# A full cross-network (CIN) recommender tower in raw Bass: indirect embedding gathers, two interaction layers with split-precision matmuls, and a three-layer top network

A Trainium2 kernel in raw Bass, reviewed for correctness before it was run.

## The reference

~~~python
import numpy as np
import jax
import jax.numpy as jnp
def _softmax(x, axis=-1):
    return jax.nn.softmax(x, axis=axis)
def _gelu(x):
    return jax.nn.gelu(x, approximate=True)
def _silu(x):
    return jax.nn.silu(x)
def _sigmoid(x):
    return jax.nn.sigmoid(x)
def _layernorm(x, axis=-1, eps=1e-05):
    m = jnp.mean(x, axis=axis, keepdims=True)
    v = jnp.var(x, axis=axis, keepdims=True)
    return (x - m) / jnp.sqrt(v + eps)
def _scatter_add(tgt, idx, src, axis=0):
    return tgt.at[idx].add(src)
def _segment_sum(src, seg, n):
    return jax.ops.segment_sum(src, seg, n)
kernel_name = 'mk_dlrm_tower_d1_rec_r8_d70751'
def setup_inputs(seed: int=0):
    np.random.seed(seed)
    _w = jnp.asarray
    def _rec_inputs():
        import jax
        import jax.numpy as jnp
        _tk = jax.random.key(seed)
        dense_ctx = jax.random.normal(jax.random.fold_in(_tk, 190), (1024, 16), jnp.float32)
        ids = jnp.stack([jax.random.randint(jax.random.fold_in(_tk, 200 + f), (1024,), 0, v, jnp.int32) for f, v in enumerate([1250, 12500, 125000, 1000, 125000, 1250, 125000, 1250, 125000, 1000, 125000, 1250, 125000, 125000, 1250, 1250, 125000, 1000, 125000, 1000, 12500, 1000, 1000, 125000, 1250, 125000, 125000, 12500, 1250, 1000, 1250, 125000, 125000, 1250, 1250, 1000, 12500, 12500, 1250])], axis=1)
        tbl_0 = 0.05 * jax.random.normal(jax.random.fold_in(_tk, 500 + 0), (1250, 16), jnp.float32)
        tbl_1 = 0.05 * jax.random.normal(jax.random.fold_in(_tk, 500 + 1), (12500, 16), jnp.float32)
        tbl_2 = 0.05 * jax.random.normal(jax.random.fold_in(_tk, 500 + 2), (125000, 16), jnp.float32)
        tbl_3 = 0.05 * jax.random.normal(jax.random.fold_in(_tk, 500 + 3), (1000, 16), jnp.float32)
        tbl_4 = 0.05 * jax.random.normal(jax.random.fold_in(_tk, 500 + 4), (125000, 16), jnp.float32)
        tbl_5 = 0.05 * jax.random.normal(jax.random.fold_in(_tk, 500 + 5), (1250, 16), jnp.float32)
        tbl_6 = 0.05 * jax.random.normal(jax.random.fold_in(_tk, 500 + 6), (125000, 16), jnp.float32)
        tbl_7 = 0.05 * jax.random.normal(jax.random.fold_in(_tk, 500 + 7), (1250, 16), jnp.float32)
        tbl_8 = 0.05 * jax.random.normal(jax.random.fold_in(_tk, 500 + 8), (125000, 16), jnp.float32)
        tbl_9 = 0.05 * jax.random.normal(jax.random.fold_in(_tk, 500 + 9), (1000, 16), jnp.float32)
        tbl_10 = 0.05 * jax.random.normal(jax.random.fold_in(_tk, 500 + 10), (125000, 16), jnp.float32)
        tbl_11 = 0.05 * jax.random.normal(jax.random.fold_in(_tk, 500 + 11), (1250, 16), jnp.float32)
        tbl_12 = 0.05 * jax.random.normal(jax.random.fold_in(_tk, 500 + 12), (125000, 16), jnp.float32)
        tbl_13 = 0.05 * jax.random.normal(jax.random.fold_in(_tk, 500 + 13), (125000, 16), jnp.float32)
        tbl_14 = 0.05 * jax.random.normal(jax.random.fold_in(_tk, 500 + 14), (1250, 16), jnp.float32)
        tbl_15 = 0.05 * jax.random.normal(jax.random.fold_in(_tk, 500 + 15), (1250, 16), jnp.float32)
        tbl_16 = 0.05 * jax.random.normal(jax.random.fold_in(_tk, 500 + 16), (125000, 16), jnp.float32)
        tbl_17 = 0.05 * jax.random.normal(jax.random.fold_in(_tk, 500 + 17), (1000, 16), jnp.float32)
        tbl_18 = 0.05 * jax.random.normal(jax.random.fold_in(_tk, 500 + 18), (125000, 16), jnp.float32)
        tbl_19 = 0.05 * jax.random.normal(jax.random.fold_in(_tk, 500 + 19), (1000, 16), jnp.float32)
        tbl_20 = 0.05 * jax.random.normal(jax.random.fold_in(_tk, 500 + 20), (12500, 16), jnp.float32)
        tbl_21 = 0.05 * jax.random.normal(jax.random.fold_in(_tk, 500 + 21), (1000, 16), jnp.float32)
        tbl_22 = 0.05 * jax.random.normal(jax.random.fold_in(_tk, 500 + 22), (1000, 16), jnp.float32)
        tbl_23 = 0.05 * jax.random.normal(jax.random.fold_in(_tk, 500 + 23), (125000, 16), jnp.float32)
        tbl_24 = 0.05 * jax.random.normal(jax.random.fold_in(_tk, 500 + 24), (1250, 16), jnp.float32)
        tbl_25 = 0.05 * jax.random.normal(jax.random.fold_in(_tk, 500 + 25), (125000, 16), jnp.float32)
        tbl_26 = 0.05 * jax.random.normal(jax.random.fold_in(_tk, 500 + 26), (125000, 16), jnp.float32)
        tbl_27 = 0.05 * jax.random.normal(jax.random.fold_in(_tk, 500 + 27), (12500, 16), jnp.float32)
        tbl_28 = 0.05 * jax.random.normal(jax.random.fold_in(_tk, 500 + 28), (1250, 16), jnp.float32)
        tbl_29 = 0.05 * jax.random.normal(jax.random.fold_in(_tk, 500 + 29), (1000, 16), jnp.float32)
        tbl_30 = 0.05 * jax.random.normal(jax.random.fold_in(_tk, 500 + 30), (1250, 16), jnp.float32)
        tbl_31 = 0.05 * jax.random.normal(jax.random.fold_in(_tk, 500 + 31), (125000, 16), jnp.float32)
        tbl_32 = 0.05 * jax.random.normal(jax.random.fold_in(_tk, 500 + 32), (125000, 16), jnp.float32)
        tbl_33 = 0.05 * jax.random.normal(jax.random.fold_in(_tk, 500 + 33), (1250, 16), jnp.float32)
        tbl_34 = 0.05 * jax.random.normal(jax.random.fold_in(_tk, 500 + 34), (1250, 16), jnp.float32)
        tbl_35 = 0.05 * jax.random.normal(jax.random.fold_in(_tk, 500 + 35), (1000, 16), jnp.float32)
        tbl_36 = 0.05 * jax.random.normal(jax.random.fold_in(_tk, 500 + 36), (12500, 16), jnp.float32)
        tbl_37 = 0.05 * jax.random.normal(jax.random.fold_in(_tk, 500 + 37), (12500, 16), jnp.float32)
        tbl_38 = 0.05 * jax.random.normal(jax.random.fold_in(_tk, 500 + 38), (1250, 16), jnp.float32)
        _rk = jax.random.fold_in(_tk, 7)
        W_top1 = 0.0693375 * jax.random.normal(jax.random.fold_in(_tk, 801), (208, 512), jnp.float32)
        W_top2 = 0.0441942 * jax.random.normal(jax.random.fold_in(_tk, 802), (512, 256), jnp.float32)
        W_top3 = 0.0625 * jax.random.normal(jax.random.fold_in(_tk, 803), (256, 1), jnp.float32)
        b_top1 = jnp.zeros((512,), jnp.float32)
        b_top2 = jnp.zeros((256,), jnp.float32)
        return (dense_ctx, ids, tbl_0, tbl_1, tbl_2, tbl_3, tbl_4, tbl_5, tbl_6, tbl_7, tbl_8, tbl_9, tbl_10, tbl_11, tbl_12, tbl_13, tbl_14, tbl_15, tbl_16, tbl_17, tbl_18, tbl_19, tbl_20, tbl_21, tbl_22, tbl_23, tbl_24, tbl_25, tbl_26, tbl_27, tbl_28, tbl_29, tbl_30, tbl_31, tbl_32, tbl_33, tbl_34, tbl_35, tbl_36, tbl_37, tbl_38, W_top1, b_top1, W_top2, b_top2, W_top3)
    dense_ctx, ids, tbl_0, tbl_1, tbl_2, tbl_3, tbl_4, tbl_5, tbl_6, tbl_7, tbl_8, tbl_9, tbl_10, tbl_11, tbl_12, tbl_13, tbl_14, tbl_15, tbl_16, tbl_17, tbl_18, tbl_19, tbl_20, tbl_21, tbl_22, tbl_23, tbl_24, tbl_25, tbl_26, tbl_27, tbl_28, tbl_29, tbl_30, tbl_31, tbl_32, tbl_33, tbl_34, tbl_35, tbl_36, tbl_37, tbl_38, W_top1, b_top1, W_top2, b_top2, W_top3 = _rec_inputs()
    def _L0_rec_setup():
        import jax, jax.numpy as jnp
        import numpy as np
        key = jax.random.key(seed)
        k1, k2, k3 = jax.random.split(key, 3)
        B, F0, D = (1024, 39, 16)
        L = 128
        hash_x = jax.random.normal(k1, (B, F0, D), dtype=jnp.float32)
        W0 = jax.random.normal(k2, (F0 * F0, L), dtype=jnp.float32) * 0.05
        W1 = jax.random.normal(k3, (F0 * (L // 2), L), dtype=jnp.float32) * 0.05
        return {'hash_x': hash_x, 'W0': W0, 'W1': W1}
    _L0_rec_all = _L0_rec_setup()
    _L0_rec_in = {k: v for k, v in _L0_rec_all.items() if k in ('W0', 'W1')}
    del _L0_rec_all
    return {'dense_ctx': dense_ctx, 'ids': ids, 'tbl_0': tbl_0, 'tbl_1': tbl_1, 'tbl_2': tbl_2, 'tbl_3': tbl_3, 'tbl_4': tbl_4, 'tbl_5': tbl_5, 'tbl_6': tbl_6, 'tbl_7': tbl_7, 'tbl_8': tbl_8, 'tbl_9': tbl_9, 'tbl_10': tbl_10, 'tbl_11': tbl_11, 'tbl_12': tbl_12, 'tbl_13': tbl_13, 'tbl_14': tbl_14, 'tbl_15': tbl_15, 'tbl_16': tbl_16, 'tbl_17': tbl_17, 'tbl_18': tbl_18, 'tbl_19': tbl_19, 'tbl_20': tbl_20, 'tbl_21': tbl_21, 'tbl_22': tbl_22, 'tbl_23': tbl_23, 'tbl_24': tbl_24, 'tbl_25': tbl_25, 'tbl_26': tbl_26, 'tbl_27': tbl_27, 'tbl_28': tbl_28, 'tbl_29': tbl_29, 'tbl_30': tbl_30, 'tbl_31': tbl_31, 'tbl_32': tbl_32, 'tbl_33': tbl_33, 'tbl_34': tbl_34, 'tbl_35': tbl_35, 'tbl_36': tbl_36, 'tbl_37': tbl_37, 'tbl_38': tbl_38, 'W_top1': W_top1, 'b_top1': b_top1, 'W_top2': W_top2, 'b_top2': b_top2, 'W_top3': W_top3, 'L0_rec_W0': _L0_rec_in['W0'], 'L0_rec_W1': _L0_rec_in['W1']}
def reference(dense_ctx, ids, tbl_0, tbl_1, tbl_2, tbl_3, tbl_4, tbl_5, tbl_6, tbl_7, tbl_8, tbl_9, tbl_10, tbl_11, tbl_12, tbl_13, tbl_14, tbl_15, tbl_16, tbl_17, tbl_18, tbl_19, tbl_20, tbl_21, tbl_22, tbl_23, tbl_24, tbl_25, tbl_26, tbl_27, tbl_28, tbl_29, tbl_30, tbl_31, tbl_32, tbl_33, tbl_34, tbl_35, tbl_36, tbl_37, tbl_38, W_top1, b_top1, W_top2, b_top2, W_top3, L0_rec_W0, L0_rec_W1):
    import jax
    import jax.numpy as jnp
    def _L0_rec_ref(hash_x, W0, W1):
        import jax, jax.numpy as jnp
        import numpy as np
        x0 = hash_x
        B, F0, D = x0.shape
        L = W0.shape[1]
        z0 = jnp.einsum('bid,bjd->bdij', x0, x0).reshape(B, D, F0 * F0)
        cur0 = jax.nn.relu(jnp.einsum('bdk,kl->bld', z0, W0))
        next_h, direct0 = jnp.split(cur0, 2, axis=1)
        Fk = next_h.shape[1]
        z1 = jnp.einsum('bid,bjd->bdij', x0, next_h).reshape(B, D, F0 * Fk)
        cur1 = jax.nn.relu(jnp.einsum('bdk,kl->bld', z1, W1))
        result = jnp.concatenate([direct0, cur1], axis=1)
        return jnp.sum(result, axis=-1)
    e = jnp.stack([tbl_0[ids[:, 0]], tbl_1[ids[:, 1]], tbl_2[ids[:, 2]], tbl_3[ids[:, 3]], tbl_4[ids[:, 4]], tbl_5[ids[:, 5]], tbl_6[ids[:, 6]], tbl_7[ids[:, 7]], tbl_8[ids[:, 8]], tbl_9[ids[:, 9]], tbl_10[ids[:, 10]], tbl_11[ids[:, 11]], tbl_12[ids[:, 12]], tbl_13[ids[:, 13]], tbl_14[ids[:, 14]], tbl_15[ids[:, 15]], tbl_16[ids[:, 16]], tbl_17[ids[:, 17]], tbl_18[ids[:, 18]], tbl_19[ids[:, 19]], tbl_20[ids[:, 20]], tbl_21[ids[:, 21]], tbl_22[ids[:, 22]], tbl_23[ids[:, 23]], tbl_24[ids[:, 24]], tbl_25[ids[:, 25]], tbl_26[ids[:, 26]], tbl_27[ids[:, 27]], tbl_28[ids[:, 28]], tbl_29[ids[:, 29]], tbl_30[ids[:, 30]], tbl_31[ids[:, 31]], tbl_32[ids[:, 32]], tbl_33[ids[:, 33]], tbl_34[ids[:, 34]], tbl_35[ids[:, 35]], tbl_36[ids[:, 36]], tbl_37[ids[:, 37]], tbl_38[ids[:, 38]]], axis=1)
    z = _L0_rec_ref(e, L0_rec_W0, L0_rec_W1)
    z = z.reshape(z.shape[0], -1)
    h = jnp.concatenate([z, dense_ctx], axis=1)
    h = jnp.maximum(h @ W_top1 + b_top1, 0.0)
    h = jnp.maximum(h @ W_top2 + b_top2, 0.0)
    y = h @ W_top3
    return y
_drawn_inputs = setup_inputs
def setup_inputs(seed=0):
    import zlib
    import numpy as np
    out = dict(_drawn_inputs(seed))
    spreads = {'b_top1': (0.0, 0.8), 'b_top2': (0.0, 0.449)}
    factors = {'tbl_0': 8.0,
     'tbl_1': 8.0,
     'tbl_2': 8.0,
     'tbl_3': 8.0,
     'tbl_4': 8.0,
     'tbl_5': 8.0,
     'tbl_6': 8.0,
     'tbl_7': 8.0,
     'tbl_8': 8.0,
     'tbl_9': 8.0,
     'tbl_10': 8.0,
     'tbl_11': 8.0,
     'tbl_12': 8.0,
     'tbl_13': 8.0,
     'tbl_14': 8.0,
     'tbl_15': 8.0,
     'tbl_16': 8.0,
     'tbl_17': 8.0,
     'tbl_18': 8.0,
     'tbl_19': 8.0,
     'tbl_20': 8.0,
     'tbl_21': 8.0,
     'tbl_22': 8.0,
     'tbl_23': 8.0,
     'tbl_24': 8.0,
     'tbl_25': 8.0,
     'tbl_26': 8.0,
     'tbl_27': 8.0,
     'tbl_28': 8.0,
     'tbl_29': 8.0,
     'tbl_30': 8.0,
     'tbl_31': 8.0,
     'tbl_32': 8.0,
     'tbl_33': 8.0,
     'tbl_34': 8.0,
     'tbl_35': 8.0,
     'tbl_36': 8.0,
     'tbl_37': 8.0,
     'tbl_38': 8.0,
     'L0_rec_W1': 8.0}
    for name, (base, spread) in spreads.items():
        noise = np.random.default_rng([zlib.crc32(name.encode()), seed]).standard_normal(out[name].shape)
        drawn = base * np.exp(spread * noise) if base else spread * noise
        out[name] = jnp.asarray(drawn.astype(out[name].dtype))
    for name, factor in factors.items():
        out[name] = (out[name] * factor).astype(out[name].dtype)
    return out
~~~

## The kernel

A first version; none has passed the check yet.

The kernel gathers 39 embedding rows per sample. It splits them into three bf16 parts, transposes them, and uses 0/1 selection matmuls to replicate fields over partitions, so that each interaction chunk is one elementwise multiply followed by a matmul. Layer 0 uses the symmetry of the pair products to shrink 39×39 pairs to 20 cyclic shifts. Each product and weight is split into a float32r high part and a low part, and three matmuls recover close to fp32 accuracy. A static event list interleaves layer 1 of one tile with layer 0 of the next. Blocks 1 to 5 run in a hardware loop on each engine, with semaphore targets offset by the trip.

~~~python
from contextlib import ExitStack
import numpy as np
import concourse.bass as bass
from concourse import mybir
ALU = mybir.AluOpType
ACT = mybir.ActivationFunctionType
AX = mybir.AxisListType
F32 = mybir.dt.float32
F32R = mybir.dt.float32r
BF16 = mybir.dt.bfloat16
I32 = mybir.dt.int32
P = 128
BATCH, FIELDS, DIM, MAPS = 1024, 39, 16, 128
NEXT = MAPS // 2
DENSE, TOP1, TOP2 = 16, 512, 256
BLOCKS = BATCH // P
HALVES = 2
TILES = BLOCKS * HALVES
DT = DIM // HALVES
COLS = DT * P
BANK = 512
NB = COLS // BANK
SHIFTS = FIELDS // 2 + 1
REP = 3
ROWS0 = REP * FIELDS
CH0 = -(-SHIFTS // REP)
CH1 = -(-FIELDS // 2)
PARTS = 3
SELS = CH0 + CH1 + 1
SEL_COPY = CH0 + CH1
TILE_EVENTS = "11T11A11" + "01" * CH0 + "1" * (CH1 - 6 - CH0)
LOOK = 5
HEAD_EVENTS = "TA" + "0" * CH0 + "-" * (LOOK + 1)
SUB_LAG = 2
NBUF = 6
RELU_LAG = LOOK
SUM_LAG = RELU_LAG + 2
POOL_SUBS = (13, 10)
GATHERS_ODD = 24
GATHER_SLOTS_ODD, GATHER_SLOTS_EVEN = 27, 18
SPLIT_AT = 21
def plan():
    events = []
    def add(kinds, tile):
        n = {"0": 0, "1": 0}
        for k in kinds:
            c = n.get(k, 0)
            if k in n:
                n[k] += 1
            events.append((k, tile if k == "1" else tile + 1, c))
    add(HEAD_EVENTS, -1)
    for t in range(TILES - 1):
        add(TILE_EVENTS, t)
    add("1" * CH1, TILES - 1)
    return events
def pairs():
    a = -np.ones((ROWS0, CH0), np.int64)
    b = -np.ones((ROWS0, CH0), np.int64)
    for s in range(SHIFTS):
        for f in range(FIELDS):
            g = (f + s) % FIELDS
            a[s % REP * FIELDS + f, s // REP] = f * FIELDS + g
            if s:
                b[s % REP * FIELDS + f, s // REP] = g * FIELDS + f
    return a, b
def selections():
    sel = np.zeros((PARTS, FIELDS, SELS, P), np.float32)
    for s in range(SHIFTS):
        for f in range(FIELDS):
            sel[:, (f + s) % FIELDS, s // REP, s % REP * FIELDS + f] = 1
    for f in range(FIELDS):
        sel[:, f, CH0 + f // 2, f % 2 * NEXT:f % 2 * NEXT + NEXT] = 1
        for r in range(REP):
            sel[:, f, SEL_COPY, r * FIELDS + f] = 1
    return sel.reshape(PARTS * FIELDS, SELS, P)
def build(nc, ids, tables, sel_in, w0a_in, w0b_in, w1_in, dense_in, top1_in, b1_in, top2_in, b2_in, top3_in, eye_in, out):
    events = plan()
    n_ev = len(events)
    head = len(HEAD_EVENTS)
    per_tile = len(TILE_EVENTS)
    per_block = HALVES * per_tile
    tile_at = [head + per_tile * t for t in range(TILES)]
    KR = PARTS * FIELDS
    steps_to, copies_to, dsubs_to, psubs_to, fills_to = [], [], [], [], []
    on_pool = []
    n = [0, 0, 0, 0, 0]
    for e, (kind, tile, c) in enumerate(events):
        step = kind in "01"
        at = (e - head) % per_tile
        par = (e - head) // per_tile % 2
        share = POOL_SUBS[par] if e >= head else CH0 - 3
        total = CH0 + CH1 if e >= head else CH0
        idx = sum(x in "01" for x in (TILE_EVENTS[:at] if e >= head else HEAD_EVENTS[:e]))
        if e >= tile_at[-1]:
            idx = e - tile_at[-1]
        pool = step and (idx * share) % total < share
        on_pool.append(pool)
        n[0] += step
        n[1] += kind in "TA"
        n[2] += step and not pool
        n[3] += pool
        n[4] += kind != "-"
        for k, to in enumerate((steps_to, copies_to, dsubs_to, psubs_to, fills_to)):
            to.append(n[k])
    def per_block_of(to):
        return to[tile_at[4]] - to[tile_at[2]]
    B_FILL, B_STEP, B_COPY = per_block_of(fills_to), per_block_of(steps_to), per_block_of(copies_to)
    B_DSUB, B_PSUB = per_block_of(dsubs_to), per_block_of(psubs_to)
    last0 = {}
    last1 = {}
    for e, (kind, tile, c) in enumerate(events):
        if kind == "0":
            last0[tile] = e
        if kind == "1":
            last1[tile] = e
    first = {}
    for e, (kind, tile, c) in enumerate(events):
        first.setdefault((kind, tile), e)
    with ExitStack() as ctx:
        def sb(name, shape, dt=F32):
            return ctx.enter_context(nc.sbuf_tensor(name, shape, dt))
        def sem(name):
            return ctx.enter_context(nc.semaphore(name))
        ids_now = sb("ids_now", [P, FIELDS], I32)
        rows = sb("rows", [P, FIELDS * DIM])
        rest = sb("rest", [P, DIM, FIELDS])
        parts = sb("parts", [P, DIM, PARTS, FIELDS], BF16)
        xparts = sb("xparts", [KR, 2, COLS], BF16)
        work = sb("work", [P, SELS * P])
        xcopy = work[0:ROWS0, 0:COLS]
        hid = sb("hid", [P, 2, COLS])
        direct = work[:, COLS:2 * COLS]
        cur = work[:, 2 * COLS:3 * COLS]
        z = sb("z", [P, NBUF, COLS])
        zh = sb("zh", [P, NBUF, COLS], F32R)
        zl = sb("zl", [P, NBUF, COLS], F32R)
        wh = sb("wh", [P, CH0 + CH1, MAPS], F32R)
        wl = sb("wl", [P, CH0 + CH1, MAPS], F32R)
        sel = sb("sel", [KR, SELS, P], BF16)
        eye = sb("eye", [P, P], BF16)
        part_d = sb("part_d", [P, 2, P])
        part_c = sb("part_c", [P, 2, P])
        feat_c = sb("feat_c", [P, BATCH])
        feat_d = sb("feat_d", [P, BATCH])
        top1 = sb("top1", [P, 2, TOP1])
        top2 = sb("top2", [P, TOP1 // P, TOP2])
        top3 = sb("top3", [P, TOP2 // P])
        b1 = sb("b1", [P, TOP1 // P])
        b2 = sb("b2", [P, TOP2 // P])
        y_row = sb("y_row", [1, BATCH])
        stage_w1 = z[:, 0:3, :].rearrange("p a c -> p (a c)")[:, 0:CH1 * MAPS]
        stage_w0a = z[:, 3, 0:CH0 * MAPS]
        stage_w0b = z[:, 4, 0:CH0 * MAPS]
        stage_sel = work[0:KR, :]
        stage_eye = z[:, 5, 0:P]
        act1 = z[:, 0:TOP1 // P, :]
        act2 = z[:, TOP1 // P:TOP1 // P + TOP2 // P, :]
        psum = ctx.enter_context(nc.psum_tensor("psum", [P, 8, BANK], F32))
        slot = [psum[:, NB * s:NB * s + NB, :] for s in range(2)]
        acc = [psum[:, 4 + NB * s:4 + NB * s + NB, :] for s in range(2)]
        ids_loaded = sem("ids_loaded")
        w_loaded = sem("w_loaded")
        sel_loaded = sem("sel_loaded")
        top_loaded = sem("top_loaded")
        gathered = sem("gathered")
        split = sem("split")
        setup_v = sem("setup_v")
        w_ready = sem("w_ready")
        sel_ready = sem("sel_ready")
        filled = sem("filled")
        copied = sem("copied")
        multiplied = sem("multiplied")
        rounded = sem("rounded")
        low_v = sem("low_v")
        low_p = sem("low_p")
        summed = sem("summed")
        hid_ready = sem("hid_ready")
        direct_ready = sem("direct_ready")
        cur_ready = sem("cur_ready")
        direct_used = sem("direct_used")
        cur_used = sem("cur_used")
        feats = sem("feats")
        top1_mm = sem("top1_mm")
        top1_act = sem("top1_act")
        top2_mm = sem("top2_mm")
        top2_act = sem("top2_act")
        top3_mm = sem("top3_mm")
        y_ready = sem("y_ready")
        stored = sem("stored")
        block = ctx.enter_context(nc.Block())
        loop_from, loop_to = 1, BLOCKS - 2
        def timeline(engine, slots_of, before=None):
            for e in range(-LOOK, tile_at[2]):
                slots_of(e, 0)
            with engine.Fori(0, loop_to - loop_from) as i:
                for e in range(tile_at[2], tile_at[4]):
                    slots_of(e, i)
            for e in range(tile_at[2 * loop_to], n_ev + SUM_LAG + 4):
                slots_of(e, 0)
        def ev(e):
            return events[e] if 0 <= e < n_ev else (None, None, None)
        def block_of(e):
            t = -1 if e < head else min((e - head) // per_tile, TILES - 1)
            at = e if e < head else e - tile_at[t]
            return t % 2, at, (t - t % 2) // 2
        @block.sync
        def _(sp):
            def load_ids(b):
                sp.dma_start(ids_now[:], ids[b]).then_inc(ids_loaded, 16)
            load_ids(0)
            sp.dma_start(stage_sel, sel_in).then_inc(sel_loaded, 16)
            sp.dma_start(stage_eye, eye_in).then_inc(sel_loaded, 16)
            sp.dma_start(stage_w0a[0:ROWS0], w0a_in).then_inc(w_loaded, 16)
            sp.dma_start(stage_w0b[0:ROWS0], w0b_in).then_inc(w_loaded, 16)
            sp.dma_start(stage_w1, w1_in).then_inc(w_loaded, 16)
            sp.dma_start(top1[:], top1_in).then_inc(top_loaded, 16)
            sp.dma_start(top2[:], top2_in).then_inc(top_loaded, 16)
            sp.dma_start(top3[:], top3_in).then_inc(top_loaded, 16)
            sp.dma_start(b1[:], b1_in).then_inc(top_loaded, 16)
            sp.dma_start(b2[:], b2_in).then_inc(top_loaded, 16)
            sp.wait_ge(setup_v, 1)
            sp.dma_start(feat_d[0:DENSE, :], dense_in).then_inc(top_loaded, 16)
            with sp.Fori(1, BLOCKS) as b:
                sp.wait_ge(gathered, b * (16 * FIELDS))
                sp.dma_start(ids_now[:], ids[bass.ds(b, 1)].rearrange("a p f -> (a p) f")).then_inc(ids_loaded, 16)
            sp.wait_ge(y_ready, NB)
            sp.dma_start(out, y_row[:]).then_inc(stored, 16)
            sp.wait_ge(stored, 16)
        @block.gpsimd
        def _(pool):
            def gather(f):
                pool.indirect_dma_start(rows[:, f * DIM:(f + 1) * DIM], None, tables[f],
                                        bass.IndirectOffsetOnAxis(ap=ids_now[:, f:f + 1], axis=0)).then_inc(gathered, 16)
            def slots_of(e, i):
                odd, at, b = block_of(e)
                if e < 0:
                    return
                slots, lo, hi, blk = ((GATHER_SLOTS_ODD, 0, GATHERS_ODD, b + 2) if odd else
                                      (GATHER_SLOTS_EVEN, GATHERS_ODD, FIELDS, b + 1))
                start = 1
                if e < head:
                    slots, start = head - 1, 0
                if odd and at == start and blk < BLOCKS:
                    pool.wait_ge(ids_loaded, 16 * (blk + 1) + i * 16)
                    pool.wait_ge(split, 4 * blk - 2 + i * 4)
                s = e - 1
                if 0 <= s < n_ev and on_pool[s]:
                    k = (steps_to[s] - 1) % NBUF
                    r = ROWS0 if events[s][0] == "0" else P
                    pool.wait_ge(rounded, steps_to[s] + i * B_STEP)
                    pool.tensor_tensor(zl[0:r, k, :], z[0:r, k, :], zh[0:r, k, :].bitcast(F32),
                                       ALU.subtract).then_inc(low_p, 1)
                if blk < BLOCKS and start <= at < start + slots:
                    n = at - start
                    for f in range(lo + (hi - lo) * n // slots, lo + (hi - lo) * (n + 1) // slots):
                        gather(f)
            pool.wait_ge(ids_loaded, 16)
            for f in range(FIELDS):
                gather(f)
            timeline(pool, slots_of)
        @block.vector
        def _(dve):
            rows_df = rows[:].rearrange("p (f d) -> p d f", d=DIM)
            def split_rows(n, b, i):
                if n == 0:
                    dve.wait_ge(gathered, 16 * FIELDS * (b + 1) + i * (16 * FIELDS))
                    if b > 0:
                        dve.wait_ge(filled, fills_to[first["T", 2 * b - 1]] + i * B_FILL)
                else:
                    dve.wait_ge(split, 4 * b + n + i * 4)
                if n == 0:
                    ins = dve.tensor_copy(parts[:, :, 0, :], rows_df)
                elif n == 1:
                    ins = dve.tensor_tensor(rest[:], rows_df, parts[:, :, 0, :], ALU.subtract)
                elif n == 2:
                    ins = dve.tensor_copy(parts[:, :, 1, :], rest[:])
                else:
                    ins = dve.tensor_tensor(parts[:, :, 2, :], rest[:], parts[:, :, 1, :], ALU.subtract)
                ins.then_inc(split, 1)
            def multiply(e, i):
                kind, tile, c = events[e]
                k = (steps_to[e] - 1) % NBUF
                if steps_to[e] > NBUF:
                    o = max(x for x in range(e) if steps_to[x] == steps_to[e] - NBUF and events[x][0] in "01")
                    if on_pool[o]:
                        dve.wait_ge(low_p, psubs_to[o] + i * B_PSUB)
                    else:
                        dve.wait_ge(low_v, dsubs_to[o] + i * B_DSUB)
                if kind == "0":
                    if c == 0:
                        dve.wait_ge(copied, copies_to[first["A", tile]] + i * B_COPY)
                    dve.wait_ge(filled, fills_to[e] + i * B_FILL)
                    src, other, to = slot[e % 2][0:ROWS0], xcopy, z[0:ROWS0, k, :]
                else:
                    if c == 0:
                        dve.wait_ge(hid_ready, tile + 1 + i * HALVES)
                    dve.wait_ge(filled, fills_to[e] + i * B_FILL)
                    src, other, to = slot[e % 2], hid[:, tile % 2, :], z[:, k, :]
                dve.tensor_tensor(to, src.rearrange("p a b -> p (a b)"), other, ALU.mult).then_inc(multiplied, 1)
            def low(e, i):
                k = (steps_to[e] - 1) % NBUF
                r = ROWS0 if events[e][0] == "0" else P
                dve.wait_ge(rounded, steps_to[e] + i * B_STEP)
                dve.tensor_tensor(zl[0:r, k, :], z[0:r, k, :], zh[0:r, k, :].bitcast(F32), ALU.subtract).then_inc(low_v, 1)
            def sum_dims(src, part, feat, lo, tile, i, ready, used, n):
                dve.wait_ge(ready, tile + 1 + i * HALVES)
                if tile >= 2:
                    dve.wait_ge(feats, 2 * (tile // 2 - 1) + n + 1 + i * 2)
                dve.tensor_reduce(part[lo:P, tile % 2, :], src[lo:P, :].rearrange("p (d b) -> p b d", d=DT),
                                  AX.X, ALU.add).then_inc(used, 1)
                if tile % 2:
                    dve.wait_ge(used, tile + 1 + i * HALVES)
                    at = tile // 2 * P
                    to = feat[lo:P, at:at + P] if isinstance(i, int) else feat[lo:P, bass.ds(at + i * P, P)]
                    dve.tensor_tensor(to, part[lo:P, 0, :], part[lo:P, 1, :], ALU.add).then_inc(feats, 1)
            def slots_of(e, i):
                odd, at, b = block_of(e)
                if 0 <= e < n_ev and events[e][0] in "01":
                    multiply(e, i)
                s = e - SUB_LAG
                if 0 <= s < n_ev and events[s][0] in "01" and not on_pool[s]:
                    low(s, i)
                if e >= head and not odd and b + 1 < BLOCKS and SPLIT_AT <= at < SPLIT_AT + 4:
                    split_rows(at - SPLIT_AT, b + 1, i)
                for tile, last in last0.items():
                    if last + SUM_LAG == e:
                        sum_dims(direct, part_d, feat_d, NEXT, tile, i, direct_ready, direct_used, 0)
                for tile, last in last1.items():
                    if last + SUM_LAG == e:
                        sum_dims(cur, part_c, feat_c, 0, tile, i, cur_ready, cur_used, 1)
            dve.memset(feat_d[0:NEXT, :], 0.0).then_inc(setup_v, 1)
            split_rows(0, 0, 0)
            split_rows(1, 0, 0)
            split_rows(2, 0, 0)
            split_rows(3, 0, 0)
            dve.wait_ge(sel_loaded, 32)
            dve.tensor_copy(sel[:].rearrange("p s m -> p (s m)"), stage_sel)
            dve.tensor_copy(eye[:], stage_eye).then_inc(sel_ready, 1)
            dve.wait_ge(w_loaded, 48)
            w0h = wh[0:ROWS0, 0:CH0, :].rearrange("p c m -> p (c m)")
            w0l = wl[0:ROWS0, 0:CH0, :].rearrange("p c m -> p (c m)")
            w1h = wh[:, CH0:CH0 + CH1, :].rearrange("p c m -> p (c m)")
            w1l = wl[:, CH0:CH0 + CH1, :].rearrange("p c m -> p (c m)")
            dve.tensor_tensor(stage_w0a[0:ROWS0], stage_w0a[0:ROWS0], stage_w0b[0:ROWS0], ALU.add).then_inc(setup_v, 1)
            dve.wait_ge(setup_v, 2)
            dve.tensor_copy(w0h, stage_w0a[0:ROWS0])
            dve.tensor_copy(w1h, stage_w1).then_inc(setup_v, 1)
            dve.wait_ge(setup_v, 3)
            dve.tensor_tensor(w0l, stage_w0a[0:ROWS0], w0h.bitcast(F32), ALU.subtract)
            dve.tensor_tensor(w1l, stage_w1, w1h.bitcast(F32), ALU.subtract).then_inc(w_ready, 1)
            dve.wait_ge(w_ready, 1)
            timeline(dve, slots_of)
            dve.wait_ge(top3_mm, 1)
            for n in range(NB):
                dve.wait_ge(top3_mm, n + 1)
                dve.tensor_copy(y_row[:, n * BANK:(n + 1) * BANK], psum[0:1, 4 + n, :]).then_inc(y_ready, 1)
        @block.scalar
        def _(act):
            def copy_out(e, i):
                kind, tile, c = events[e]
                act.wait_ge(filled, fills_to[e] + i * B_FILL)
                if kind == "T":
                    src = slot[e % 2][0:KR].rearrange("p a b -> p (a b)").bitcast(BF16)[:, 0:COLS]
                    act.copy(xparts[:, tile % 2, :], src).then_inc(copied, 1)
                else:
                    act.copy(xcopy, slot[e % 2][0:ROWS0].rearrange("p a b -> p (a b)")).then_inc(copied, 1)
            def round_high(e, i):
                k = (steps_to[e] - 1) % NBUF
                r = ROWS0 if events[e][0] == "0" else P
                act.wait_ge(multiplied, steps_to[e] + i * B_STEP)
                if steps_to[e] > NBUF:
                    act.wait_ge(summed, steps_to[e] - NBUF + i * B_STEP)
                act.copy(zh[0:r, k, :], z[0:r, k, :]).then_inc(rounded, 1)
            def relu0(tile, i):
                a = acc[tile % 2].rearrange("p a b -> p (a b)")
                act.wait_ge(summed, steps_to[last0[tile]] + i * B_STEP)
                if tile >= 1:
                    act.wait_ge(direct_used, tile + i * HALVES)
                act.activation(direct[NEXT:P, :], a[NEXT:P], ACT.Relu).then_inc(direct_ready, 1)
                act.activation(hid[0:NEXT, tile % 2, :], a[0:NEXT], ACT.Relu)
                act.activation(hid[NEXT:P, tile % 2, :], a[0:NEXT], ACT.Relu).then_inc(hid_ready, 1)
            def relu1(tile, i):
                act.wait_ge(summed, steps_to[last1[tile]] + i * B_STEP)
                if tile >= 1:
                    act.wait_ge(cur_used, tile + i * HALVES)
                act.activation(cur, acc[tile % 2].rearrange("p a b -> p (a b)"), ACT.Relu).then_inc(cur_ready, 1)
            def slots_of(e, i):
                if 0 <= e < n_ev:
                    if events[e][0] in "01":
                        round_high(e, i)
                    elif events[e][0] in "TA":
                        copy_out(e, i)
                for tile, last in last0.items():
                    if last + RELU_LAG == e:
                        relu0(tile, i)
                for tile, last in last1.items():
                    if last + RELU_LAG == e:
                        relu1(tile, i)
            act.wait_ge(w_ready, 1)
            timeline(act, slots_of)
            act.wait_ge(top_loaded, 6 * 16)
            for n in range(NB):
                for m in range(TOP1 // P):
                    act.wait_ge(top1_mm, n * (TOP1 // P) + m + 1)
                    act.activation(act1[:, m, n * BANK:(n + 1) * BANK], psum[:, n * 4 + m, :], ACT.Relu,
                                   bias=b1[:, m:m + 1]).then_inc(top1_act, 1)
            for n in range(NB):
                for m in range(TOP2 // P):
                    act.wait_ge(top2_mm, n * (TOP2 // P) + m + 1)
                    act.activation(act2[:, m, n * BANK:(n + 1) * BANK], psum[:, n * 2 + m, :], ACT.Relu,
                                   bias=b2[:, m:m + 1]).then_inc(top2_act, 1)
        @block.tensor
        def _(pe):
            def fill(e, i):
                kind, tile, c = events[e]
                uses = [x for x in range(e % 2, e, 2) if events[x][0] != "-"]
                if uses and events[uses[-1]][0] in "01":
                    pe.wait_ge(multiplied, steps_to[uses[-1]] + i * B_STEP)
                elif uses:
                    pe.wait_ge(copied, copies_to[uses[-1]] + i * B_COPY)
                to = slot[e % 2]
                if kind == "T":
                    pe.wait_ge(split, 4 * (tile // 2) + 4 + i * 4)
                    flat = to[0:KR].rearrange("p a b -> p (a b)").bitcast(BF16)
                    for d in range(DT):
                        src = parts[:, tile % 2 * DT + d, :, :].rearrange("p r f -> p (r f)")
                        ins = pe.transpose(flat[:, d * P:(d + 1) * P], src, eye[:])
                    ins.then_inc(filled, 1)
                    return
                if kind == "A":
                    pe.wait_ge(copied, copies_to[first["T", tile]] + i * B_COPY)
                m = P if kind == "1" else ROWS0
                s = {"0": c, "1": CH0 + c, "A": SEL_COPY}[kind]
                for n in range(NB):
                    ins = pe.matmul(to[0:m, n, :], sel[:, s, 0:m], xparts[:, tile % 2, n * BANK:(n + 1) * BANK],
                                    start=True, stop=True)
                ins.then_inc(filled, 1)
            def product(e, i):
                kind, tile, c = events[e]
                k = (steps_to[e] - 1) % NBUF
                r = ROWS0 if kind == "0" else P
                w = c if kind == "0" else CH0 + c
                chunks = CH0 if kind == "0" else CH1
                a = acc[tile % 2]
                if c == 0 and kind == "0" and tile >= 2:
                    pe.wait_ge(cur_ready, tile - 1 + i * HALVES)
                if c == 0 and kind == "1":
                    pe.wait_ge(hid_ready, tile + 1 + i * HALVES)
                pe.wait_ge(rounded, steps_to[e] + i * B_STEP)
                for j, (w_, z_) in enumerate(((wh, zh), (wl, zh), (wh, zl))):
                    if j == 2:
                        if on_pool[e]:
                            pe.wait_ge(low_p, psubs_to[e] + i * B_PSUB)
                        else:
                            pe.wait_ge(low_v, dsubs_to[e] + i * B_DSUB)
                    for n in range(NB):
                        ins = pe.matmul(a[:, n, :], w_[0:r, w, :], z_[0:r, k, n * BANK:(n + 1) * BANK],
                                        start=(c == 0 and j == 0), stop=(c == chunks - 1 and j == 2))
                ins.then_inc(summed, 1)
            def slots_of(e, i):
                if 0 <= e < n_ev and events[e][0] in "01":
                    product(e, i)
                if 0 <= e + LOOK < n_ev and events[e + LOOK][0] != "-":
                    fill(e + LOOK, i)
            pe.wait_ge(sel_ready, 1)
            pe.wait_ge(w_ready, 1)
            timeline(pe, slots_of)
            pe.wait_ge(top_loaded, 6 * 16)
            pe.wait_ge(feats, 2 * BLOCKS)
            pe.wait_ge(cur_ready, TILES)
            pe.wait_ge(multiplied, steps_to[-1])
            for n in range(NB):
                for m in range(TOP1 // P):
                    for q, f in enumerate((feat_c, feat_d)):
                        ins = pe.matmul(psum[:, n * 4 + m, :], top1[:, q, m * P:(m + 1) * P],
                                        f[:, n * BANK:(n + 1) * BANK], start=(q == 0), stop=(q == 1))
                    ins.then_inc(top1_mm, 1)
            for n in range(NB):
                pe.wait_ge(top1_act, (n + 1) * (TOP1 // P))
                for m in range(TOP2 // P):
                    for q in range(TOP1 // P):
                        ins = pe.matmul(psum[:, n * 2 + m, :], top2[:, q, m * P:(m + 1) * P],
                                        act1[:, q, n * BANK:(n + 1) * BANK], start=(q == 0), stop=(q == TOP1 // P - 1))
                    ins.then_inc(top2_mm, 1)
            for n in range(NB):
                pe.wait_ge(top2_act, (n + 1) * (TOP2 // P))
                for q in range(TOP2 // P):
                    ins = pe.matmul(psum[0:1, 4 + n, :], top3[:, q:q + 1], act2[:, q, n * BANK:(n + 1) * BANK],
                                    start=(q == 0), stop=(q == TOP2 // P - 1))
                ins.then_inc(top3_mm, 1)
def kernel(**inputs):
    import concourse.bacc as bacc
    from concourse.bass_utils import run_bass_kernel_spmd
    nc = bacc.Bacc("TRN2", target_bir_lowering=False, num_devices=1)
    arrays = {}
    def given(name, a):
        a = np.ascontiguousarray(a)
        arrays[name] = a
        return nc.dram_tensor(name, a.shape, mybir.dt.from_np(a.dtype), kind="ExternalInput").ap()
    def rows_of(w, index):
        w = np.concatenate([w, np.zeros((1, w.shape[1]), w.dtype)])
        return w[index].reshape(index.shape[0], -1)
    w0 = np.asarray(inputs["L0_rec_W0"])
    w1 = np.asarray(inputs["L0_rec_W1"])
    a, b = pairs()
    w1_at = np.arange(CH1)[None, :] * P + np.arange(P)[:, None]
    w1_at[w1_at >= FIELDS * NEXT] = -1
    t1 = np.asarray(inputs["W_top1"])
    top1 = np.zeros((P, 2, TOP1), t1.dtype)
    top1[:, 0] = t1[NEXT:NEXT + MAPS]
    top1[NEXT:, 1] = t1[0:NEXT]
    top1[0:DENSE, 1] = t1[NEXT + MAPS:]
    args = [
        given("ids_dram", np.asarray(inputs["ids"]).reshape(BLOCKS, P, FIELDS)),
        [given(f"tbl_{f}_dram", np.asarray(inputs[f"tbl_{f}"])) for f in range(FIELDS)],
        given("sel_dram", selections().reshape(PARTS * FIELDS, SELS * P)),
        given("w0a_dram", rows_of(w0, a)),
        given("w0b_dram", rows_of(w0, b)),
        given("w1_dram", rows_of(w1, w1_at)),
        given("dense_dram", np.asarray(inputs["dense_ctx"]).T),
        given("top1_dram", top1),
        given("b1_dram", np.asarray(inputs["b_top1"]).reshape(-1, P).T),
        given("top2_dram", np.asarray(inputs["W_top2"]).reshape(-1, P, TOP2).transpose(1, 0, 2)),
        given("b2_dram", np.asarray(inputs["b_top2"]).reshape(-1, P).T),
        given("top3_dram", np.asarray(inputs["W_top3"]).reshape(-1, P).T),
        given("eye_dram", np.eye(P, dtype=np.float32)),
        nc.dram_tensor("y_dram", (1, BATCH), F32, kind="ExternalOutput").ap(),
    ]
    build(nc, *args)
    r = run_bass_kernel_spmd(nc, [arrays], core_ids=[0])
    return r.results[0]["y_dram"].reshape(BATCH, 1)
~~~

## The check

The check is the build for the chip, then a run in the instruction-level simulator with its race detector on. The run must end, and the outputs must be finite and agree with the reference within bounds. The ways it can end:

A. it passes
B. a data race: two accesses to the same memory (SBUF, PSUM or DRAM) that nothing orders, a PSUM bank conflict among them
C. a semaphore race: a wait that different increments can meet, or an increment or clear that is not ordered with a wait and can change what the wait sees
D. deadlock or hang: instructions wait on each other for ever, whether the build finds the cycle, the simulator stops, or the run times out
E. NaN or inf turns up in an output or on the way
F. wrong values: finite, but they differ from the reference by more than the check allows
G. a read of memory that was never written or still holds another tile's data, or an access out of bounds
H. the build refuses the kernel: no space, an operand or instruction that the hardware rules do not allow, or a check of the builder such as low-precision accumulation
I. the chip stops the program with an error

## The review, before the run

**Event arithmetic.** `TILE_EVENTS` has 8+14+7 = 29 events: 20 "1", 7 "0", T and A. The head has 15, so `n_ev` = 15+15·29+20 = 470. One block is 58 events, which is even, so `slot[e % 2]` repeats per trip. It holds 54 steps, and 54 % 6 = 0, so ring index `k` repeats too. Per block there are 4 copies, 58 fills, 23 Pool subtractions and 31 Vector ones. For the loop's tiles `on_pool` depends only on tile parity and position, so it is periodic. The five trips cover tiles 2 to 11, and the tail resumes at `tile_at[12]`.

**z/zh/zl ring.**
- `multiply` waits for the low subtraction six steps back. That subtraction itself waited on `rounded`, so both readers of `z` are done.
- `round_high` waits on `multiplied` and on `summed` six steps back. This covers the subtraction and the PE as readers of `zh`.
- `zl` is rewritten only after `rounded`, which carries the same `summed` wait.

**PSUM.**
- Slots use banks 0–3. `fill` waits for `multiplied` or `copied` of the slot's previous user.
- `acc` uses banks 4–7. Layer 1 starts after `hid_ready`, which follows all three layer-0 reads on ACT. Layer 0 of tile t waits `cur_ready` ≥ t−1, which is relu1 of tile t−2.
- The eight bf16 transposes fill exactly one 2 KiB bank. Each is 128 columns wide, so every pair of elements is an aligned word, as the Trainium skill's PSUM page requires.
- The second and third top layers reuse banks only after `top1_act` or `top2_act`.

**Single-buffered SBUF.**
- `xcopy` and `hid`: ACT has already waited on a later `multiplied` before it overwrites them.
- `xparts`: `filled` for T follows tile t−2's last fill in PE order.
- `direct` and `cur`: guarded by `direct_used` and `cur_used`.
- `parts`: `split_rows` waits for T of tile 2b−1.
- `act1` and `act2` lie over `z`. They are written after `feats` = 16 and after every low part has been consumed by the PE.

**Gathers.** Block blk waits `split` ≥ 4·blk−2, the point after the second split instruction, which is the last reader of `rows`. `ids_now` is reloaded after 624·b increments of `gathered`. The next gathers need that reload, so no wait can be met by a later block's increments. The head issues 24 and tile 0 issues 15, for 39 in all. `blk` ends at 7.

**Other semaphores.** Each has a single producing engine, or is waited on only at its full DMA total (32, 48, 96).

**Deadlock.** The PE at slot e needs `multiplied` of e+3, whose fill was issued at slot e−2. A's fill at tile slot 0 needs ACT slot 2, which needs only fills issued before that. In the head, fill 17 waits on multiply 15, which waits on relu0(0), which needs only product 8. No cycle appears.

**Place of least trust.** Guards evaluated once in Python but executed on every trip. `if tile >= 2` in `sum_dims` is false for cur tile 1 in the loop body, so on later trips (tiles 3, 5, …) there is no `feats` wait before `part_c[:, 1]` is overwritten. The previous reader is on the same engine. Between the two, cur tile 2 of the earlier trip waits `feats` ≥ 2+2i, which is exactly that add. The hole is closed. The PE's `tile >= 2` and ACT's `tile >= 1` are true for every loop tile they apply to.

**Indices and unwritten bytes.** Shifts 0–19 cover each unordered pair once. Shift 20 and field 39 have zero selections and zero weights, and their PSUM rows are still written. `feat_d[0:64]` is cleared before the dense load, which waits on `setup_v`. The rows of `top1` match direct, cur and dense.

**Space.** SBUF comes to about 167 KB per partition. PSUM is exactly full.

**Numerics.** Three bf16 parts rebuild the embeddings almost to fp32. The dropped low×low term is negligible.

What remains is builder acceptance: float32r output from a GpSimd subtract, and register use in the long loop bodies.

A 0.64, B 0.08, C 0.04, D 0.04, E 0.01, F 0.05, G 0.02, H 0.11, I 0.01

Forecast: A

## The result

The version passed the check.

## Why

The version passed the build and the simulator with the race detector on. The explanation below comes from reading the code. No variant was run, so every slip named here is marked "not run".

**Loop over blocks.** The body is traced once for `tile_at[2]` to `tile_at[4]` and serves five trips, with targets shifted by terms such as `i * B_STEP`. That needs one block to be a true period.
- A block has 58 events, so `slot[e % 2]` repeats.
- It has 54 steps, so `k = (steps_to[e] - 1) % NBUF` with `NBUF = 6` repeats.
- `on_pool` depends on tile parity and on the position in the tile, so 23 Pool and 31 Vector subtractions recur on every trip.

With a ring of five (and with `stage_eye` and `act2`, which need `z[:, 5]`, placed elsewhere), 54 is not a multiple. The first step of a later trip would then reuse a buffer last used four steps before, while its wait reaches five steps back. ACT could then overwrite `zh` while the PE still reads it for the step four before, a data race (not run).

**The z, zh, zl ring.** `multiply` waits for the subtraction of six steps before, through `low_p` or `low_v`. That subtraction had waited on `rounded`, so neither ACT nor the subtracting engine still reads `z`. `act.wait_ge(summed, steps_to[e] - NBUF + i * B_STEP)` protects `zh` from overwriting a matmul's input. `zl` inherits this protection, because `low` waits on `rounded`. Program order on the PE gives a second guard: `multiplied` implies `filled` for that step, and its fill is issued after the product five events before, so after the product six steps back.

**PSUM.** The slots hold banks 0–3 and the accumulators banks 4–7. A slot is refilled only after its last reader has signalled `multiplied` or `copied`. Layer 1 reuses layer 0's accumulator after `hid_ready`, which the last of the three ReLU instructions raises. Layer 0 of tile t waits for relu1 of tile t−2 through `pe.wait_ge(cur_ready, tile - 1 + i * HALVES)`. Each accumulator pair is therefore free before `start=` clears it.

**Gather buffers.** The last reader of `rows` is the second split instruction. `pool.wait_ge(split, 4 * blk - 2 + i * 4)` names it: for block 1 the value is 2, for block 2 it is 6. A target of `4 * blk - 3` would, at least for block 1, let gathers overwrite `rows` while `rest` is being computed (not run). `ids_now` is reloaded only after all gathers of the previous block, by `sp.wait_ge(gathered, b * (16 * FIELDS))`. The next gathers need that reload. So the 39 transfers sharing `gathered` are only ever awaited at a full total; the Trainium skill's DMA page warns that a smaller count does not tell which data have landed.

**The Python guard in `sum_dims`.** The loop body holds the sums of cur tiles 1 and 2 and direct tiles 3 and 4. For cur tile 1, `if tile >= 2` is false, so no trip emits that wait. On trip i this code serves tile 1+2i and overwrites `part_c[:, 1]`. The earlier reader is the add made on trip i−1. Later in trip i−1, the code for cur tile 2 waits for `feats` ≥ 2+2(i−1), which is that add. Vector therefore passes the add's completion before the next trip.

**Values.** The 39 fields are odd in number, so shifts 0–19 name each unordered pair once, and `pairs()` gives the indices of both weights, which a Vector add sums during setup. Shift 20 and field 39 have zero selections and zero weights.

The evidence does not settle the accuracy margin. It also does not settle whether all three matmuls per chunk are needed.

## On a chip

The simulator pass leaves open how a chip rounds when ScalarE, VectorE and GpSimd write float32r, on which the high and low parts depend; nothing shown measures that. The cross-quadrant hang in the Trainium skill's Vector engine page does not seem to apply: by the code, wherever a Vector `tensor_tensor` has two SBUF inputs, they start at the same partition.

## The review in hindsight

The forecast was right. Two steps decided it. The first was the period count: 58 events, 54 steps, "54 % 6 = 0", and 23 and 31 subtractions. It shows that slots, ring index and choice of engine repeat on all five trips. The second was taking the most doubtful place, the guard `if tile >= 2`, and finding the wait that stands in for it: "cur tile 2 of the earlier trip waits `feats` ≥ 2+2i, which is exactly that add".

There is one small gap. "Each has a single producing engine, or is waited on only at its full DMA total (32, 48, 96)" does not cover `ids_loaded`, which is awaited at `16 * (blk + 1)`. It is safe because each load follows all gathers of the block before, and those gathers needed the load before it, so only one is in flight. The review's line under Gathers, that no wait can be met by a later block's increments, holds for it too but does not name it. The 0.11 kept for a build refusal rested on float32r output from GpSimd and on register use in the long loop bodies, which the code alone could not decide. The build accepted both.

## What to carry to other kernels

When a loop body is traced once and its semaphore targets are shifted by a multiple of the trip, count the period first. Ring index, buffer parity and the choice of engine must all repeat per trip. Then list each `if` that Python decides at trace time, and find which wait orders the access on the later trips where the guard would have been true. When several DMAs share a semaphore, check that every wait stands at a full total and that nothing further on that semaphore can be issued before it is met.
